# A change to a kernel

A Trainium2 kernel in raw Bass. Each change is traced through the code before it is run; then its result is given, and at the end why.

## The inputs

The reference program's inputs, by name, type and shape:

~~~text
x: float32 [8, 512, 32, 32]
L0_conv_Wq: float32 [512, 512]
L0_conv_bq: float32 [512]
L0_conv_Wk: float32 [512, 512]
L0_conv_bk: float32 [512]
L0_conv_Wv: float32 [512, 512]
L0_conv_bv: float32 [512]
L1_conv_weight: float32 [512, 512, 3, 3]
L1_conv_bias: float32 [512]
L1_conv_mask_weight: float32 [512]
L1_conv_filter: float32 [512, 1]
~~~

## The kernel

This version passes the check below. Parts that the changes do not touch are left out, as marked.

~~~python
from contextlib import ExitStack
import concourse.bass as bass
from concourse import mybir
F32 = mybir.dt.float32
F16 = mybir.dt.float16
I32 = mybir.dt.int32
ALU = mybir.AluOpType
ACT = mybir.ActivationFunctionType
AX = mybir.AxisListType
P = 128
B, C, HW = 8, 512, 32
S = HW * HW
NC = C // P
HALF = 512
TOK = 128
D = 64
SEG = C // D
HPI = S // TOK
HPH = HALF // TOK
GRP = 16
WSCALE = 256.0
EPS = 1e-5
ROUND = 12582912.0
MAGIC = float(0x5F3759DF)
UNITS = SEG
MAX_QUOTA = [2, 3, 3, 3, 3, 2, 0, 0]
C_ID, C_GRP, C_ONE, C_ROWI, C_ROWP, C_COLI, C_COLP, C_END = 0, 128, 256, 320, 354, 388, 424, 460
UC = 192
UNIT_SLOTS = (1, 2, 4, 5)
UQ = B * len(UNIT_SLOTS)
PAIRS = B // 2
K8 = 2 * NC
PW = HW + 2
TJ = HW // 4
BLK = PW * (TJ + 1)
RK = 4 * BLK
NPOS = 6
U_AT = (0, 2, 3, 4, 5, 1)
VN = K8 * PW * TJ
B_Q, B_K, B_CONV, B_MASKW, B_FILT = 0, 4, 8, 12, 16
class Count:
    def __init__(self, per):
        self.n, self.per, self.i, self.entry = 0, per, None, 0
    def loop(self, i):
        self.i, self.entry = i, self.n
    def done(self, passes):
        assert self.n - self.entry == self.per, (self.n - self.entry, self.per)
        self.i, self.n = None, self.entry + self.per * passes
    def value(self):
        return self.n if self.i is None else self.i * self.per + self.n
def bank_turn(n, period, banks=3):
    left = (0, 4, 2)[period % banks]
    def bank_of(k):
        k %= period
        return k % banks if k < period - left else (k - period) % 2
    return bank_of(n), next(d for d in range(1, period) if bank_of(n - d) == bank_of(n))
def ring_items(u, nxt, prev, v_units, stat):
    first = sum(MAX_QUOTA[:u])
    tiles = [("max", first + k) for k in range(MAX_QUOTA[u])] if nxt else []
    at = {"a": tiles[0:1], "b": tiles[1:2], "c": tiles[2:]}
    at["d"] = [("value", u // 2)] if v_units and u % 2 else []
    if nxt and u == UNITS - 2:
        at["d"].append(("shift", 0))
# ... lines 64 to 67 left out
    if prev == "direct":
        at["d"] = [x for x in at["d"] if x[0] != "den"]
    return at
def stat_units(s, more):
    if more:
        return (4, 6) if s == 1 else ()
    return (3, 5) if s == 3 else ()
def den_direct(s, more):
    return not more and s >= HPH
FIRST_ORDER = (0, 2, 1, 3)
def build(nc, x, wqT, wkT, wvT, chan, bv, wcu, const, out):
    x_img = x.rearrange("b (c p) s -> b p c s", p=P)
    out_img = out.rearrange("b (c p) s -> b p c s", p=P)
    x1 = nc.dram_tensor("x1_scratch", (B, C, S), F32, kind="Internal").ap()
    u_dram = nc.dram_tensor("u_scratch", (P, NPOS * 2, UQ * UC), F16, kind="Internal").ap()
    u_unit = u_dram.rearrange("p a (q n) -> q p a n", n=UC)
    x1_pair = x1.rearrange("(g i) (c p) s -> g c p i s", p=P, i=2)
    out_pair = out.rearrange("(g i) (c p) s -> g c p i s", p=P, i=2)
    recip_row = nc.dram_tensor("recip_scratch", (2, 512), F32, kind="Internal").ap()
    x1_img = x1.rearrange("b (c p) s -> b p c s", p=P)
    top = ExitStack()
    with top:
        def sem(name):
            return top.enter_context(nc.semaphore(name))
        def sb(stack, name, shape, dt):
            return stack.enter_context(nc.sbuf_tensor(name, shape, dt))
        cst = sb(top, "cst", [P, C_END], F32)
        prm = sb(top, "prm", [P, 20], F32)
        bn = sb(top, "bn", [P, K8, 2, 6], F32)
        mv = sb(top, "mv", [P, K8, 2], F32)
        gmv = sb(top, "gmv", [P, K8, 2], F32)
        dm = sb(top, "dm", [P, K8], F32)
        ve = sb(top, "ve", [P, K8], F32)
        nt = sb(top, "nt", [P, 2, K8], F32)
        rstd = sb(top, "rstd", [P, K8], F32)
        nbias = sb(top, "nbias", [P, K8], F32)
        mxy = sb(top, "mxy", [P, 4, K8], F32)
        mwf = sb(top, "mwf", [P, NC], F32)
        ident = cst[:, C_ID:C_ID + P]
        grp = cst[:, C_GRP:C_GRP + P]
        ones = cst[:, C_ONE:C_ONE + D]
        bank = [top.enter_context(nc.psum_tensor(f"bank{k}", [P, 512], F32)) for k in range(8)]
        sc_bank = bank[0:3]
        v_ring = bank[3:6]
        pv_bank = bank[6]
        qk_bank = bank[7]
        s_const = sem("const_loaded")
        s_stat = sem("stat_step")
        s_passed = sem("passed")
        s1 = {n: sem(n) for n in (
            "w_loaded0", "w_loaded1", "w_hi_done", "w_split", "x_loaded", "x_first0", "x_first1", "x_first2",
            "x_first3", "xr_loaded0", "xr_loaded1", "kb_clear", "xn_ready", "xn_hi", "xn_split",
            "qk_ready", "qk_out", "qk_full", "qk_split", "qk_moved", "ring_full", "ring_free",
            "min_done", "shift_sent", "shift_row", "scores_full", "exp_done", "pv_done", "sum0", "sum1",
            "u_in", "u_act", "u_pool",
            "u_out0", "u_out1", "u_out2", "den_full", "pv_out", "den_out", "den_in", "recip_done", "recip_out", "recip_in", "o_done", "resid_done", "x1_stored", "value_out")}
        def statistics(dve, signal, step, cols):
            def chain(ins):
                ins.then_inc(signal, 1)
                step.n += 1
            def sync():
                dve.wait_ge(signal, step.value())
            def moments(k, half, src):
                chain(dve.bn_stats(bn[:, k, half], src))
            def aggregate():
                sync()
                dve.sem_inc(s_passed, 1)
                for k in range(cols):
                    chain(dve.bn_aggr(mv[:, k], bn[:, k]))
            def centre(src, release):
                chain(dve.tensor_copy(gmv[:, 0:cols].rearrange("p c k -> p (c k)"), src[:, 0:2 * cols]))
                sync()
                dve.sem_inc(release, 1)
                chain(dve.tensor_tensor(dm[:, 0:cols], mv[:, 0:cols, 0], gmv[:, 0:cols, 0], ALU.subtract))
                sync()
                chain(dve.tensor_tensor(dm[:, 0:cols], dm[:, 0:cols], dm[:, 0:cols], ALU.mult))
            def finish(src, release):
                v, t0, t1, rs = ve[:, 0:cols], nt[:, 0, 0:cols], nt[:, 1, 0:cols], rstd[:, 0:cols]
                chain(dve.scalar_tensor_tensor(out=v, in0=src[:, 0:cols], scalar=EPS, in1=gmv[:, 0:cols, 1],
                                               op0=ALU.add, op1=ALU.add))
                sync()
                dve.sem_inc(release, 1)
                chain(dve.tensor_scalar(t0.bitcast(I32), v.bitcast(I32), 1, None, ALU.logical_shift_right))
                sync()
                chain(dve.tensor_scalar(rs.bitcast(I32), t0.bitcast(I32), -1.0, MAGIC, ALU.mult, ALU.add))
                for _ in range(4):
                    sync()
                    chain(dve.tensor_tensor(t0, rs, rs, ALU.mult))
                    sync()
                    chain(dve.scalar_tensor_tensor(out=t1, in0=t0, scalar=-0.5, in1=v,
                                                   op0=ALU.mult, op1=ALU.mult))
                    sync()
                    chain(dve.scalar_tensor_tensor(out=rs, in0=t1, scalar=1.5, in1=rs,
                                                   op0=ALU.add, op1=ALU.mult))
                sync()
                chain(dve.scalar_tensor_tensor(out=nbias[:, 0:cols], in0=gmv[:, 0:cols, 0], scalar=-1.0, in1=rs,
                                               op0=ALU.mult, op1=ALU.mult))
            return moments, aggregate, centre, finish
        def stat_steps(cols):
            return 2 * cols, 3 * cols, 3 * cols + 3, 3 * cols + 3 + 3 + 12 + 1
        _, STAT_AGG, STAT_DEV, STAT_STEPS = stat_steps(NC)
        S2_MOM, S2_AGG, S2_DEV, S2_STEPS = stat_steps(K8)
        def statistics_sum(pe, dst, k, cols):
            if k == 0:
                return pe.matmul(dst[:, 0:2 * cols], grp, mv[:, 0:cols].rearrange("p c k -> p (c k)"),
                                 start=True, stop=True)
            return pe.matmul(dst[:, 0:cols], grp, dm[:, 0:cols], start=True, stop=True)
        st1 = ExitStack()
        xs = sb(st1, "xs", [P, NC, HALF], F32)
        w_hi = sb(st1, "w_hi", [P, 3, NC, C], F16)
        w_lo = sb(st1, "w_lo", [P, 3, NC, C], F16)
        xn32 = sb(st1, "xn32", [P, HALF], F32)
        xn_hi = sb(st1, "xn_hi", [P, 2, NC, HALF], F16)
        xn_lo = sb(st1, "xn_lo", [P, 2, NC, HALF], F16)
        bv_row = sb(st1, "bv_row", [P, C], F32)
        qk_hi = sb(st1, "qk_hi", [P, 2, NC, HALF], F16)
        qk_lo = sb(st1, "qk_lo", [P, 2, NC, HALF], F16)
        qk32 = sb(st1, "qk32", [P, 2, HALF], F32)
        val, xr, k_a, q_a, k_b, q_b = ([] for _ in range(6))
        for half in range(2):
            if half == 1:
                u_g = sb(st1, "u_g", [P, 3, UC], F32)
                u_t = sb(st1, "u_t", [P, 2, UC], F32)
                u_w = [sb(st1, f"u_w{n}", [P, 2, 2, UC], F16) for n in range(3)]
            own = [(val, "val", [P, HPH, C], F32), (xr, "xr", [P, NC, HALF], F32)] + [
                (v, name, [P, SEG, HALF], F16) for v, name in ((k_a, "k_a"), (q_a, "q_a"), (k_b, "k_b"), (q_b, "q_b"))]
            for v, name, shape, dt in own if half == 0 else own[2:] + own[:2]:
                v.append(sb(st1, f"{name}{half}", shape, dt))
        prob = sb(st1, "prob", [P, 8, 512], F32)
        psum_acc = sb(st1, "prob_sum", [P, 2, 2, 512], F32)
        nmax = sb(st1, "nmax", [P, SEG, 2], F32)
        nmin = sb(st1, "nmin", [P, SEG], F32)
        shift = sb(st1, "shift", [SEG, 2, TOK], F16)
        pv_sb = sb(st1, "pv_sb", [P, 512], F32)
        den_sb = sb(st1, "den_sb", [P, 512], F32)
        den_col = sb(st1, "den_col", [P, 8], F32)
        recip_col = sb(st1, "recip_col", [P, 8], F32)
        q_av, q_bv = ([v[half][:].rearrange("p (j e) t -> p e j t", e=2) for half in range(2)] for v in (q_a, q_b))
        stage = prob[:].rearrange("p (a k) n -> p a k n", a=2)
        PER_RING = HPI * (16 + 1 + 1) + 2 * HPH + 2
        def tokens(s):
            return s // HPH, slice((s % HPH) * TOK, (s % HPH + 1) * TOK)
        st1.close()
        st2 = top.enter_context(ExitStack())
        tile2 = [sb(st2, f"tile2_{n}", [P, 2, S], F32) for n in range(2)]
        r_mem = sb(st2, "r_mem", [P, K8 * RK + TJ + 1], F32)
# ... lines 214 to 227 left out
        NV, NU = len(v_ring2), len(u_slab)
# ... lines 229 to 232 left out
        QR = K8 * PW
        d_of = [r_left[:, 3 * QR - 1:4 * QR - 1, 0:TJ]] + [r_row[:, q * QR:(q + 1) * QR, 0:TJ] for q in range(4)] \
            + [r_row[:, 0:QR, 1:TJ + 1]]
        rows, cols, wrow, wcol = (tab_mem[:, k] for k in range(4))
        rows, wrow = rows[:, :, 0:PW], wrow[:, :, 0:PW]
        mask_v = [v[:, 0:RK].rearrange("p (q n) -> p q n", q=4) for v in (t_a, t_b)]
        def v_view(v):
            return v.rearrange("p (k h w) -> p k h w", k=K8, h=PW)
        def v_rows(v):
            return v.rearrange("p (r w) -> p r w", w=TJ)
        s2 = {n: sem(n) for n in (
            "u_loaded0", "u_loaded1", "u_loaded2", "u_loaded3", "u_used", "tile_in0", "tile_in1", "stat2_step",
            "sum2_full", "sum2_free", "pad_clear", "mask_step", "tables", "r_normed", "mask_out", "mask_used",
            "relu_done", "v_step", "v_made", "v_cast", "v_split", "conv_full", "free0", "free1", "y_step",
            "final_done", "res_in0", "res_in1", "y_stored0", "y_stored1", "tile_stored0", "tile_stored1")}
        def bank_at(pos, co):
            return bank[4 * (pos % 2) + co]
        def free_sem(pos):
            return s2[f"free{pos % 2}"]
        def freed(pair, pos, co):
            return 12 * pair + 4 * (pos // 2) + co + 1
        block = top.enter_context(nc.Block())
        @block.sync
        def _(sp):
# ... lines 257 to 268 left out
            sp.sem_inc(s1["xr_loaded0"], 16)
# ... lines 270 to 282 left out
            def send_shift(h, s):
                half, tok = tokens(s)
                sp.wait_ge(s1["shift_sent"], h + 1)
                sp.dma_start(q_b[half][D:D + 1, :, tok], shift[:, s % 2]).then_inc(s1["shift_row"], 16)
            def send_sums(h):
                sp.wait_ge(s1["den_out"], h + 1)
                for e in range(2):
                    sp.dma_start(den_col[e * D:(e + 1) * D], den_sb[e * D:e * D + 1].rearrange("a (p n) -> a p n", n=8))\
                        .then_inc(s1["den_in"], 16)
                sp.wait_ge(s1["recip_done"], h + 1)
                sp.dma_start(recip_row.rearrange("e (p n) -> (e p) n", n=8), recip_col[:]).then_inc(s1["recip_out"], 16)
                sp.wait_ge(s1["recip_out"], 16 * (h + 1))
                for e in range(2):
                    sp.dma_start(den_sb[e * D:(e + 1) * D], recip_row[e].partition_broadcast(D))\
                        .then_inc(s1["recip_in"], 16)
            def store_x1(t, img, half):
                sp.wait_ge(s1["resid_done"], 1 + 4 * (t + 1))
                sp.sem_inc(s_passed, 1)
                sp.dma_start(x1_img[img][:, :, half * HALF:(half + 1) * HALF], xr[half][:]).then_inc(s1["x1_stored"], 16)
            def load_unit(q):
                sp.wait_ge(s1["u_pool"], 9 * q + 8)
                sp.dma_start(u_g[:], wcu[q]).then_inc(s1["u_in"], 16)
            def store_unit(q, n):
                sp.wait_ge(s1["u_pool"], 9 + 9 * q + (1, 5, 9)[n])
                sp.dma_start(u_unit[q][:, 4 * n:4 * n + 4], u_w[n][:].rearrange("p a l n -> p (a l) n")).then_inc(s1[f"u_out{n}"], 16)
            def load_x(img, n):
                if n == 0:
                    sp.wait_ge(s1["xn_hi"], 8 * img)
                if n in (1, 2):
                    sp.wait_ge(s_stat, img * STAT_STEPS + NC * n)
                if n == 3:
                    sp.wait_ge(s1["xn_hi"], 8 * img + 4)
                half = n % 2
                sp.dma_start(xs[:], x_img[img][:, :, half * HALF:(half + 1) * HALF]).then_inc(s1["x_loaded"], 16)
            def load_tile(pair, n):
                if n < 2 and pair > 0:
                    sp.wait_ge(s2["r_normed"], K8 * (pair - 1) + 2 * (n + 3))
                if 2 <= n < 6:
                    place = FIRST_ORDER.index(n - 2) if pair == 0 else n - 2
                    sp.wait_ge(s2["stat2_step"], S2_STEPS * pair + 4 * (place + 1))
                if n >= 6:
                    sp.wait_ge(s2["r_normed"], K8 * pair + 2 * (n - 5))
                sp.dma_start(tile2[n % 2][:], x1_pair[pair, n % 4]).then_inc(s2[f"tile_in{n % 2}"], 16)
            def load_slab(n):
                at, ky = U_AT[n // 3 % NPOS], n % 3
                if n >= NU:
                    m = n - NU
                    if m % 3 == 2:
                        sp.wait_ge(s2["conv_full"], NC * (m // 3 + 1))
                    else:
                        sp.wait_ge(s2["u_used"], 2 * (m // 3) + m % 3 + 1)
                sp.dma_start(u_slab[n % NU][:].rearrange("p l c n -> p l (c n)"),
                             u_dram[:, 2 * at:2 * at + 2, ky * NC * C:(ky + 1) * NC * C]).then_inc(s2[f"u_loaded{n % NU}"], 16)
            def slot(img, s, prev=True, nxt=True, more=True, ahead=True):
# ... lines 337 to 371 left out
                if s == 0 and not ahead:
                    sp.wait_ge(s1["xn_hi"], 8 * B)
                    sp.wait_ge(s1["x1_stored"], 16 + 16 * 4)
                    load_tile(0, 0)
# ... lines 376 to 398 left out
            for n in range(3):
                sp.sem_inc(s1[f"u_out{n}"], 16)
            sp.wait_ge(s1["kb_clear"], 6)
            move_qk(0, 0, 0, first=True)
            move_qk(1, 0, 0, first=True)
# ... lines 404 to 424 left out
            def load_res(pair, co):
                if pair == PAIRS - 1 and co >= 2:
                    sp.wait_ge(s2["r_normed"], K8 * pair + 2 * (co + 1))
                    sp.dma_start(tile2[co % 2][:], x1_pair[pair, co]).then_inc(s2[f"res_in{co % 2}"], 16)
                    return
                uses = 2 * pair + co // 2
                if uses > 0:
                    sp.wait_ge(s2[f"y_stored{co % 2}"], 16 * uses)
                sp.dma_start(res[co % 2][:], x1_pair[pair, co]).then_inc(s2[f"res_in{co % 2}"], 16)
            def store_out(pair, co):
                sp.wait_ge(s2["final_done"], NC * pair + co + 1)
                if pair == PAIRS - 1 and co >= 2:
                    sp.dma_start(out_pair[pair, co], tile2[co % 2][:]).then_inc(s2[f"tile_stored{co % 2}"], 16)
                else:
                    sp.dma_start(out_pair[pair, co], res[co % 2][:]).then_inc(s2[f"y_stored{co % 2}"], 16)
# ... lines 440 to 480 left out
        def _(pe):
            ring = Count(PER_RING)
            def take():
                b, ago = bank_turn(ring.n, PER_RING)
                if ring.n >= ago:
                    pe.wait_ge(s1["ring_free"], ring.value() + 3 - ago)
                dst = v_ring[b]
                ring.n += 1
                return dst
            def stat_item(img, k):
                dst = take()
                pe.wait_ge(s_stat, img * STAT_STEPS + (STAT_AGG, STAT_DEV)[k])
                statistics_sum(pe, dst, k, NC).then_inc(s1["ring_full"], 1)
            def first_pair_stat(k):
                dst = take()
                pe.wait_ge(s2["stat2_step"], (S2_AGG, S2_DEV)[k])
                statistics_sum(pe, dst, k, K8).then_inc(s1["ring_full"], 1)
            def project_qk(t, half, which, j, first=False):
                w = 1 - which
                pe.wait_ge(s1["xn_split"], 2 + 4 * (t + 1))
                dst = qk_bank
                if first:
# ... lines 503 to 513 left out
            def project_value(t, half, g):
                pe.wait_ge(s1["xn_split"], 2 + 4 * (t + 1))
                dst = take()
                steps = [(a, b, c) for c in range(NC) for a, b in
                         ((xn_hi, w_hi), (xn_hi, w_lo), (xn_lo, w_hi))]
                for n, (a, b, c) in enumerate(steps):
                    mm = pe.matmul(dst[:], a[:, half, c, g * TOK:(g + 1) * TOK], b[:, 2, c],
                                   start=(n == 0), stop=(n == len(steps) - 1))
                mm.then_inc(s1["ring_full"], 1)
            def max_tile(s, m):
                half, tok = tokens(s)
                dst = take()
                pe.matmul(dst[:].rearrange("p (k t) -> p k t", t=TOK), q_a[half][:, m // 2, tok],
                          k_a[half][:, 4 * (m % 2):4 * (m % 2) + 4, tok],
                          start=True, stop=True).then_inc(s1["ring_full"], 1)
            def shift_item(h):
                dst = take()
                pe.wait_ge(s1["min_done"], h + 1)
                pe.matmul(dst[0:SEG, 0:TOK], nmin[:], ident, start=True, stop=True).then_inc(s1["ring_full"], 1)
            def den_item(h, par):
                dst = take()
                pe.wait_ge(s1["sum0"], 7 + 7 * (h + 1))
                pe.matmul(dst[0:D, :], ones, psum_acc[:, par, 0], start=True, stop=True)
                pe.wait_ge(s1["sum1"], 7 + 7 * (h + 1))
                pe.matmul(dst[D:P, :], ones, psum_acc[:, par, 1], start=True, stop=True).then_inc(s1["ring_full"], 1)
            def scores(h, s, u, part):
                half, tok = tokens(s)
                k_op, q_op = ((k_a, q_av), (k_b, q_bv))[part]
                for e in range(2):
                    b, ago = bank_turn(s * 16 + u * 2 + e, 16 * HPI)
                    if part == 0:
                        pe.wait_ge(s1["exp_done"], 16 * h + 2 * u + e + 5 - ago)
                    mm = pe.matmul(sc_bank[b][:].rearrange("p (j t) -> p j t", t=TOK), k_op[half][:, u, tok],
                                   q_op[half][:, e, :, tok], start=(part == 0), stop=(part == 1))
                    if part == 1:
                        mm.then_inc(s1["scores_full"], 1)
# ... lines 550 to 568 left out
            def weigh_pair(h, s, n, direct=False):
                weigh(h, s, 2 * n, direct)
                weigh(h, s, 2 * n + 1, direct)
# ... lines 572 to 638 left out
            def group_sum(pair, k):
                pe.wait_ge(s2["stat2_step"], S2_STEPS * pair + (S2_AGG, S2_DEV)[k])
                pe.wait_ge(free_sem(k), freed(pair - 1, k, NC - 1))
                statistics_sum(pe, bank_at(k, NC - 1), k, K8).then_inc(s2["sum2_full"], 1)
            def filter_rows(pair, pos, ky, co):
                g = NPOS * pair + pos
                slab = u_slab[(3 * g + ky) % NU]
                image = v_view(v_ring2[g % NV][:, 0]), v_view(v_ring2[g % NV][:, 1])
                for n, (c, l, v) in enumerate((c, l, v) for c in range(NC) for l, v in ((0, 0), (0, 1), (1, 0))):
                    mm = pe.matmul(bank_at(pos, co)[:].rearrange("p (i n) -> p i n", i=2),
                                   slab[:, l, c, co * P:(co + 1) * P],
                                   image[v][:, 2 * c:2 * c + 2, ky:ky + HW].rearrange("p i h w -> p i (h w)"),
                                   start=(ky == 0 and n == 0), stop=(ky == 2 and n == 3 * NC - 1))
                return mm
            def bank_wait(pair, pos, co):
                g = NPOS * pair + pos
                if g >= 2:
                    pe.wait_ge(free_sem(pos), 4 * (g // 2 - 1) + co + 1)
                if co == NC - 1 and pos in (2, 3) and pair < PAIRS - 1:
                    pe.wait_ge(s2["sum2_free"], 2 * pair + pos - 1)
                if g == 0 and co == NC - 1:
                    pe.wait_ge(s1["den_out"], B * HPI)
                if g == 1 and co == 0:
                    pe.wait_ge(s1["pv_out"], B * HPI + 1)
# ... lines 663 to 687 left out
        def _(act):
            def normed(img, half, c, first=False):
                k = 4 * half + c
                act.wait_ge(s_stat, (img + 1) * STAT_STEPS)
                dst = xn32
                if first:
                    dst = psum_acc[:, c // 2, c % 2]
                    if half == 1:
                        act.wait_ge(s1["xn_split"], k - 1)
                    src = xs[:, c] if half else xr[0][:, c]
                else:
                    act.wait_ge(s1["x_loaded"], 64 * img - 16 * (1 - half))
                    act.wait_ge(s1["xn_split"], img * 8 + k + 2)
                    src = xs[:, c]
                act.activation(dst[:], src, ACT.Identity,
                               bias=nbias[:, c:c + 1], scale=rstd[:, c:c + 1]).then_inc(s1["xn_ready"], 1)
                act.activation(xn_hi[:, half, c], src, ACT.Identity,
                               bias=nbias[:, c:c + 1], scale=rstd[:, c:c + 1]).then_inc(s1["xn_hi"], 1)
            def qk_evacuate(t, which, j, first=False):
                act.wait_ge(s1["qk_ready"], 8 * t + 4 * which + j + 1)
                act.wait_ge(s1["qk_split"], 8 * t + 4 * which + j + 1)
                col = (B_K, B_Q)[which] + j
                src = pv_bank if first and j % 2 else qk_bank
                act.activation(qk32[:, j % 2], src[:], ACT.Identity, bias=prm[:, col:col + 1],
                               scale=1.0 / WSCALE).then_inc(s1["qk_full"], 1)
                if j == 0 and not first:
                    act.wait_ge(s1["qk_moved"], 192 * t)
                act.activation(qk_hi[:, which, j], src[:], ACT.Identity, bias=prm[:, col:col + 1],
                               scale=1.0 / WSCALE).then_inc(s1["qk_out"], 1)
            def exp_tile(h, s, u, e, added=True):
                act.wait_ge(s1["scores_full"], 16 * h + 2 * u + e + 1)
                act.wait_ge(s1["pv_done"], 16 * h + 2 * u + e + 1)
                if added:
                    act.wait_ge(s1[f"sum{e}"], 7 * h + (u + 4 if u < 4 else 7 + max(u - 4, 1)))
                act.activation(prob[:, (2 * u + e) % 8], sc_bank[bank_turn(s * 16 + 2 * u + e, 16 * HPI)[0]][:], ACT.Exp,
                               scale=float(D) ** -0.5).then_inc(s1["exp_done"], 1)
            def evacuate_pv(h):
                act.wait_ge(s1["pv_done"], 8 + 16 * (h + 1))
                act.wait_ge(s1["o_done"], h + 1)
                act.activation(pv_sb[:], pv_bank[:], ACT.Copy).then_inc(s1["pv_out"], 1)
            def unit_first(q):
                act.wait_ge(s1["u_in"], 16 * q + 16)
                act.activation(u_g[:], u_g[:], ACT.Copy, scale=WSCALE).then_inc(s1["u_act"], 1)
                act.wait_ge(s1["u_out0"], 16 * q + 16)
                act.wait_ge(s1["u_act"], 6 * q + 1)
                act.activation(u_w[0][:, :, 0], u_g[:, 0:2], ACT.Copy).then_inc(s1["u_act"], 1)
            def unit_second(q):
                act.wait_ge(s1["u_out1"], 16 * q + 16)
                act.wait_ge(s1["u_pool"], 9 + 9 * q + 4)
                act.activation(u_w[1][:, :, 0], u_t[:], ACT.Copy).then_inc(s1["u_act"], 1)
                act.activation(u_g[:, 2], u_g[:, 2], ACT.Copy, scale=2.0).then_inc(s1["u_act"], 1)
                act.activation(u_g[:, 1], u_g[:, 1], ACT.Copy, scale=4.0).then_inc(s1["u_act"], 1)
            def unit_third(q):
                act.wait_ge(s1["u_out2"], 16 * q + 16)
                act.wait_ge(s1["u_pool"], 9 + 9 * q + 8)
                act.activation(u_w[2][:, :, 0], u_t[:], ACT.Copy).then_inc(s1["u_act"], 1)
            def norm_tile(pair, n):
                c, i = n // 2, n % 2
                act.wait_ge(s2[f"tile_in{c % 2}"], 16 * (4 * pair + 2 + c // 2 + 1))
                act.activation(r_k[:, n, :, 1:HW + 1, 0:TJ].rearrange("p q h w -> p h w q"),
                               tile2[c % 2][:, i].rearrange("p (h w q) -> p h w q", h=HW, q=4),
                               ACT.Identity, bias=nbias[:, n:n + 1], scale=rstd[:, n:n + 1])\
                    .then_inc(s2["r_normed"], 1)
            def relu(pair, n):
                act.wait_ge(s2["mask_used"], K8 * pair + n + 1)
                v = r_flat[:, n]
                act.activation(v, v, ACT.Relu).then_inc(s2["relu_done"], 1)
            def cast_v(g):
                act.wait_ge(s2["v_made"], g + 1)
                if g >= NV:
                    act.wait_ge(s2["conv_full"], NC * (g - NV + 1))
                act.activation(v_ring2[g % NV][:, 0], v32[:], ACT.Copy).then_inc(s2["v_cast"], 1)
            def evacuate_first(pair, pos, co):
                g = NPOS * pair + pos
                act.wait_ge(s2["conv_full"], NC * g + co + 1)
                if pair > 0:
                    act.wait_ge(s2["final_done"], NC * (pair - 1) + co + 1)
                act.activation(y[:, co, pos], bank_at(pos, co)[:], ACT.Copy,
                               scale=(1.0 / 1024, -1.0 / 1536, 0.0, 1.0 / 6144)[pos]).then_inc(free_sem(pos), 1)
            def slot(img, s, prev=True, more=True):
# ... lines 768 to 770 left out
                for u in range(UNITS):
# ... lines 772 to 788 left out
                    if not more:
                        if s == 3 and u >= 6 or s == 4 and u in (0, 1, 3, 4, 6, 7):
                            if s == 3 and u == 6:
                                act.wait_ge(s2["stat2_step"], S2_STEPS)
                                act.wait_ge(s2["pad_clear"], 3)
                            norm_tile(0, u - 6 if s == 3 else (2, 3, 0, 4, 5, 0, 6, 7)[u])
# ... lines 795 to 829 left out
            for pair in range(PAIRS):
# ... lines 831 to 839 left out
                if more:
                    act.wait_ge(s2["stat2_step"], S2_STEPS * (pair + 2))
                    act.wait_ge(s2["v_made"], g + 6)
                    for n in range(K8):
# ... lines 844 to 852 left out
        def _(pool):
            def add_tile(h, s, kc):
                pool.wait_ge(s1["exp_done"], 4 + 16 * h + 2 * kc + 2)
                acc = psum_acc[:, s % 2, 1]
                pool.wait_ge(s1["sum1"], 7 + 7 * h + kc - 1)
                in0 = prob[:, 1] if kc == 1 else acc
                nc.gpsimd.tensor_tensor(acc, in0, prob[:, (2 * kc + 1) % 8], ALU.add).then_inc(s1["sum1"], 1)
            def divide(h):
                pool.wait_ge(s1["pv_out"], 1 + h + 1)
                pool.wait_ge(s1["recip_in"], 32 * (h + 1))
                nc.gpsimd.tensor_tensor(den_sb[:], pv_sb[:], den_sb[:], ALU.mult).then_inc(s1["o_done"], 1)
            def residual(h, s):
                half, tok = tokens(s)
                pool.wait_ge(s1["o_done"], 1 + h + 1)
                o_v = den_sb[:].rearrange("p (j t) -> p j t", t=TOK)
                nc.gpsimd.tensor_tensor(xr[half][:, :, tok], xr[half][:, :, tok], o_v, ALU.add)\
                    .then_inc(s1["resid_done"], 1)
            def unit_first(q):
                pool.wait_ge(s1["u_act"], 6 * q + 2)
                nc.gpsimd.tensor_tensor(u_w[0][:, :, 1], u_g[:, 0:2], u_w[0][:, :, 0], ALU.subtract)\
                    .then_inc(s1["u_pool"], 1)
                nc.gpsimd.tensor_tensor(u_t[:, 0], u_g[:, 0], u_g[:, 1], ALU.add).then_inc(s1["u_pool"], 1)
                pool.wait_ge(s1["u_pool"], 9 * q + 9 + 2)
                nc.gpsimd.tensor_tensor(u_t[:, 1], u_t[:, 0], u_g[:, 2], ALU.subtract).then_inc(s1["u_pool"], 1)
                nc.gpsimd.tensor_tensor(u_t[:, 0], u_t[:, 0], u_g[:, 2], ALU.add).then_inc(s1["u_pool"], 1)
            def unit_second(q):
                pool.wait_ge(s1["u_act"], 6 * q + 5)
                nc.gpsimd.tensor_tensor(u_w[1][:, :, 1], u_t[:], u_w[1][:, :, 0], ALU.subtract)\
                    .then_inc(s1["u_pool"], 1)
                nc.gpsimd.tensor_tensor(u_g[:, 0], u_g[:, 0], u_g[:, 1], ALU.add).then_inc(s1["u_pool"], 1)
                pool.wait_ge(s1["u_pool"], 9 * q + 9 + 6)
                nc.gpsimd.tensor_tensor(u_t[:, 1], u_g[:, 0], u_g[:, 2], ALU.subtract).then_inc(s1["u_pool"], 1)
                nc.gpsimd.tensor_tensor(u_t[:, 0], u_g[:, 0], u_g[:, 2], ALU.add).then_inc(s1["u_pool"], 1)
            def unit_third(q):
                pool.wait_ge(s1["u_act"], 6 * q + 6)
                nc.gpsimd.tensor_tensor(u_w[2][:, :, 1], u_t[:], u_w[2][:, :, 0], ALU.subtract)\
                    .then_inc(s1["u_pool"], 1)
            def mask_tile(pair, n):
                if n == 0:
                    pool.wait_ge(s2["tables"], pair + 1)
                    if pair > 0:
                        pool.wait_ge(s2["v_made"], NPOS * pair)
                if n >= 2:
                    pool.wait_ge(s2["mask_used"], K8 * pair + n - 1)
                wide = [P, 4, PW, TJ + 1]
                nc.gpsimd.tensor_tensor(
                    mask_v[n % 2].rearrange("p q (h w) -> p q h w", h=PW), wrow[:, n].unsqueeze(1).unsqueeze(3).broadcast_to(wide),
                    wcol[:, n].rearrange("p (q w) -> p q w", q=4).unsqueeze(2).broadcast_to(wide), ALU.subtract)\
                    .then_inc(s2["mask_out"], 1)
            def slot(img, s, prev=True, more=True):
                h = img * HPI + s
                for u in range(UNITS):
                    if not more:
                        if s == 3 and u == 4:
                            pool.wait_ge(s1["qk_moved"], 192 * 2 * B)
                            pool.wait_ge(s1["value_out"], B * HPI)
                            nc.gpsimd.memset(r_row[:, :, TJ:TJ + 1], 0.0).then_inc(s2["pad_clear"], 1)
                            nc.gpsimd.memset(r_blk[:, :, 0:TJ], 0.0).then_inc(s2["pad_clear"], 1)
                            nc.gpsimd.memset(r_blk[:, :, BLK - TJ - 1:BLK - 1], 0.0).then_inc(s2["pad_clear"], 1)
                        if s == 5 and u >= 5:
                            mask_tile(0, u - 5)
                        if s == 6 and u < 5:
                            mask_tile(0, u + 3)
                    if u == 0 and prev and not den_direct(s - 1, more):
                        add_tile(h - 1, (s - 1) % HPI, SEG - 1)
                    if u >= 2 and not den_direct(s, more):
                        add_tile(h, s, u - 1)
                    if u == 6 and prev:
                        divide(h - 1)
                    if u == 7 and prev:
                        if s % HPH == 1:
                            pool.wait_ge(s1[f"xr_loaded{s // HPH}"], 16 * (img + 1))
                        residual(h - 1, (s - 1) % HPI)
                    if s in UNIT_SLOTS:
                        q = len(UNIT_SLOTS) * img + UNIT_SLOTS.index(s)
                        if u == 3:
                            unit_first(q)
                        if u == 5:
                            unit_second(q)
                        if u == 7:
                            unit_third(q)
            for half in range(2):
                nc.gpsimd.memset(k_b[half][D:P], 0.0).then_inc(s1["kb_clear"], 1)
                nc.gpsimd.memset(q_b[half][D:P], 0.0).then_inc(s1["kb_clear"], 1)
            pool.wait_ge(s1["kb_clear"], 4)
            for half in range(2):
                nc.gpsimd.memset(k_b[half][D:D + 1], 8.0).then_inc(s1["kb_clear"], 1)
            pool.sem_inc(s1["sum1"], 7)
            pool.sem_inc(s1["u_pool"], 9)
            pool.sem_inc(s1["resid_done"], 1)
            slot(0, 0, prev=False)
            with pool.Fori(0, B - 2) as i:
                for s in range(1, HPI):
                    slot(i, s)
                slot(i + 1, 0)
            for s in range(1, HPI):
                slot(B - 2, s)
            slot(B - 1, 0)
            for s in range(1, HPI):
                slot(B - 1, s, more=False)
            divide(B * HPI - 1)
            residual(B * HPI - 1, HPI - 1)
            for pair in range(1, PAIRS):
                for n in range(K8):
                    mask_tile(pair, n)
        @block.vector
        def _(dve):
            ring = Count(PER_RING)
            step = Count(STAT_STEPS)
            def item():
                dve.wait_ge(s1["ring_full"], ring.value() + 1)
                src = v_ring[bank_turn(ring.n, PER_RING)[0]]
                ring.n += 1
                return src
            step2 = Count(0)
            moments, aggregate, centre, finish = statistics(dve, s_stat, step, NC)
            moments2, aggregate2, centre2, finish2 = statistics(dve, s2["stat2_step"], step2, K8)
            def split_norm(img, half, c, first=False):
                src = psum_acc[:, c // 2, c % 2] if first else xn32[:]
                k = 4 * half + c
                dve.wait_ge(s1["xn_ready"], img * 8 + k + 1)
                dve.wait_ge(s1["xn_hi"], img * 8 + k + 1)
                dve.tensor_tensor(xn_lo[:, half, c], src, xn_hi[:, half, c], ALU.subtract)\
                    .then_inc(s1["xn_split"], 1)
            def split_qk(t, which, j):
                n = 8 * t + 4 * which + j
                dve.wait_ge(s1["qk_full"], n + 1)
                dve.wait_ge(s1["qk_out"], 1 + n + 1)
                dve.tensor_tensor(qk_lo[:, which, j], qk32[:, j % 2], qk_hi[:, which, j], ALU.subtract)\
                    .then_inc(s1["qk_split"], 1)
            def add_tile(h, s, kc):
                dve.wait_ge(s1["exp_done"], 4 + 16 * h + 2 * kc + 1)
                acc = psum_acc[:, s % 2, 0]
                dve.wait_ge(s1["sum0"], 7 + 7 * h + kc - 1)
                in0 = prob[:, 0] if kc == 1 else acc
                dve.tensor_tensor(acc, in0, prob[:, (2 * kc) % 8], ALU.add).then_inc(s1["sum0"], 1)
            def max_item(h, m):
                src = item()
                if m == 0:
                    dve.wait_ge(s1["min_done"], h)
                dve.tensor_reduce(nmax[:, m // 2, m % 2:m % 2 + 1], src[:], AX.X, ALU.max, negate=True)\
                    .then_inc(s1["ring_free"], 1)
                if m == 15:
                    dve.wait_ge(s1["ring_free"], 2 + ring.value())
                    dve.tensor_tensor(nmin[:], nmax[:, :, 0], nmax[:, :, 1], ALU.min).then_inc(s1["min_done"], 1)
            def shift_item(h, s):
                src = item()
                if s > 0:
                    dve.wait_ge(s1["shift_row"], 16 * (h - 1))
                dve.tensor_scalar(shift[:, s % 2], src[0:SEG, 0:TOK], 0.125, None, ALU.mult)\
                    .then_inc(s1["shift_sent"], 1)
                dve.wait_ge(s1["shift_sent"], h + 1)
                dve.sem_inc(s1["ring_free"], 1)
            def value_item(h, half, g):
                src = item()
                dve.scalar_tensor_tensor(out=val[half][:, g], in0=src[:], scalar=1.0 / WSCALE, in1=bv_row[:],
                                         op0=ALU.mult, op1=ALU.add).then_inc(s1["value_out"], 1)
                dve.wait_ge(s1["value_out"], h + 1)
                dve.sem_inc(s1["ring_free"], 1)
            def den_item(h):
                src = item()
                dve.wait_ge(s1["resid_done"], h + 1)
                dve.tensor_copy(den_sb[:], src[:]).then_inc(s1["den_out"], 1)
                dve.wait_ge(s1["den_out"], h + 1)
                dve.sem_inc(s1["ring_free"], 1)
            def den_from_bank(h):
                dve.wait_ge(s1["den_full"], h - (B * HPI - HPH) + 1)
                dve.wait_ge(s1["resid_done"], h + 1)
                dve.tensor_copy(den_sb[:], qk_bank[:]).then_inc(s1["den_out"], 1)
            def invert_sums(h):
                dve.wait_ge(s1["den_in"], 32 * (h + 1))
                dve.wait_ge(s1["resid_done"], h + 1)
                dve.reciprocal(recip_col[:], den_col[:]).then_inc(s1["recip_done"], 1)
            def stat_item(img, k):
                src = item()
                (centre, finish)[k](src, s1["ring_free"])
            def first_pair_stat(k):
                src = item()
                (centre2, finish2)[k](src, s1["ring_free"])
# ... lines 1032 to 1034 left out
            def chain(ins):
                ins.then_inc(s2["mask_step"], 1)
                mstep.n += 1
            def sync():
                dve.wait_ge(s2["mask_step"], mstep.n)
            def tile_moments(pair, c):
                dve.wait_ge(s2[f"tile_in{c % 2}"], 16 * (4 * pair + c // 2 + 1))
                for i in range(2):
                    for half in range(2):
                        moments2(2 * c + i, half, tile2[c % 2][:, i, half * HALF:(half + 1) * HALF])
            def group_sum(pair, k):
                dve.wait_ge(s2["sum2_full"], 2 * (pair - 1) + k + 1)
                (centre2, finish2)[k](bank_at(k, NC - 1), s2["sum2_free"])
            def table(lo, n):
                return cst[:, lo:lo + n].unsqueeze(1).broadcast_to([P, K8, n])
            def over(v, n):
                return v.unsqueeze(2).broadcast_to([P, K8, n])
            def sums(pair, n):
                dve.wait_ge(s2["r_normed"], K8 * pair + n + 1)
                chain(dve.tensor_reduce(rows[:, n], r_k[:, n].rearrange("p q h w -> p h q w"), AX.XY, ALU.add))
                chain(dve.tensor_reduce(cols[:, n].rearrange("p (q w) -> p q w", q=4),
                                        r_k[:, n].rearrange("p q h w -> p q w h"), AX.X, ALU.add))
# ... lines 1057 to 1094 left out
            def mask_tile(pair, n):
                dve.wait_ge(s2["mask_out"], K8 * pair + n + 1)
                v = r_flat[:, n]
                dve.scalar_tensor_tensor(out=v, in0=mask_v[n % 2], scalar=-1.0, in1=v,
                                         op0=ALU.max, op1=ALU.mult).then_inc(s2["mask_used"], 1)
            def v_chain(ins):
                ins.then_inc(s2["v_step"], 1)
                vstep.n += 1
            def blend(out, a, f, b):
                return dve.scalar_tensor_tensor(out=v_rows(out), in0=a, scalar=f, in1=b, op0=ALU.mult, op1=ALU.add)
# ... lines 1105 to 1131 left out
            def split_v(pair, pos):
                g = NPOS * pair + pos
                v = v_ring2[g % NV]
                dve.wait_ge(s2["v_cast"], g + 1)
                dve.wait_ge(s2["v_made"], g + 1)
                dve.tensor_tensor(v[:, 1], v32[:], v[:, 0], ALU.subtract).then_inc(s2["v_split"], 1)
            def y_chain(ins):
                ins.then_inc(s2["y_step"], 1)
                ystep.n += 1
            def y_sync():
                dve.wait_ge(s2["y_step"], ystep.n)
            def add_m(out, m, f, other):
                return dve.scalar_tensor_tensor(out=out, in0=m, scalar=f, in1=other, op0=ALU.mult, op1=ALU.add)
# ... lines 1145 to 1171 left out
            def final(pair, co):
                own = tile2[co % 2] if pair == PAIRS - 1 and co >= 2 else res[co % 2]
                v = own[:].rearrange("p i (n k) -> p (i n) k", k=4)
                dve.wait_ge(free_sem(5), freed(pair, 5, co))
                dve.wait_ge(s2[f"res_in{co % 2}"], 16 * (2 * pair + co // 2 + 1))
                dve.scalar_tensor_tensor(out=v, in0=y[:, co].rearrange("p k n -> p n k"),
                                         scalar=prm[:, B_CONV + co:B_CONV + co + 1], in1=v,
                                         op0=ALU.add, op1=ALU.add).then_inc(s2["final_done"], 1)
            def slot(img, s, prev=True, nxt=True, more=True, ahead=True):
                h = img * HPI + s
# ... lines 1182 to 1268 left out
            for n, k in enumerate((1, 0, 2)):
                dve.wait_ge(s1[f"w_loaded{n % 2}"], 16 * (n // 2 + 1))
                hi, lo = (t_[:, k].rearrange("p c n -> p (c n)") for t_ in (w_hi, w_lo))
                src = stage[:, n % 2].rearrange("p c n -> p (c n)")
                dve.tensor_scalar(hi, src, WSCALE, None, ALU.mult).then_inc(s1["w_hi_done"], 1)
                dve.wait_ge(s1["w_hi_done"], n + 1)
                dve.scalar_tensor_tensor(out=lo, in0=src, scalar=WSCALE, in1=hi,
                                         op0=ALU.mult, op1=ALU.subtract).then_inc(s1["w_split"], 1)
                if n == 0:
                    for c in range(NC):
# ... lines 1279 to 1358 left out
_INS = ["x", "wqT", "wkT", "wvT", "chan", "bv", "wcu", "const"]
# ... lines 1360 to 1372 left out
def kernel(**inputs):
# ... lines 1374 to 1392 left out
    args = [nc.dram_tensor(k, arrays[k].shape, mybir.dt.from_np(arrays[k].dtype), kind="ExternalInput").ap()
            for k in _INS]
    out = nc.dram_tensor("out", (B, C, S), F32, kind="ExternalOutput").ap()
# ... lines 1396 to 1399 left out
~~~

## The check

Each version is built for the chip and then run in the instruction-level simulator with its race detector on. The run must end, and the outputs must be finite and agree with the reference within bounds. A version can fail by a data race, a semaphore race, a deadlock, NaN or inf, wrong values, a read of memory that it has not written, or a refusal by the build. The simulator fills memory that was never written with NaN and refuses most reads of bytes that still belong to an earlier tile. The race detector takes semaphore waits and drains, with what follows from them, as order. Queue order serves between TensorE's matmuls and transposes, except in the row-tile case below; on another engine it does not order a compute instruction's write after an earlier compute instruction's read, whatever the distance. It also counts as data races, when nothing orders them, two engines on one PSUM bank and 32-partition quadrant, reads included; two matmuls from different row tiles of one tiling mode into one bank and quadrant; and two Pool instructions in which different Q7 cores both read or both write the same 16 partitions, the cores being counted from each operand's start partition. A wait on an engine's compute instruction covers its earlier compute instructions. Most reads of SBUF or PSUM bytes last written under another tensor's name are refused, padding included.

## Change 1, to the kernel above

~~~diff
--- before.py
+++ after.py
@@ -21,7 +21,7 @@
 WSCALE = 256.0
 EPS = 1e-5
 ROUND = 12582912.0
-MAGIC = float(0x5F3759DF)
+ROOT_STEPS = 7
 UNITS = SEG
 MAX_QUOTA = [2, 3, 3, 3, 3, 2, 0, 0]
 C_ID, C_GRP, C_ONE, C_ROWI, C_ROWP, C_COLI, C_COLP, C_END = 0, 128, 256, 320, 354, 388, 424, 460
@@ -142,31 +142,34 @@
                 sync()
                 chain(dve.tensor_tensor(dm[:, 0:cols], dm[:, 0:cols], dm[:, 0:cols], ALU.mult))
             def finish(src, release):
-                v, t0, t1, rs = ve[:, 0:cols], nt[:, 0, 0:cols], nt[:, 1, 0:cols], rstd[:, 0:cols]
-                chain(dve.scalar_tensor_tensor(out=v, in0=src[:, 0:cols], scalar=EPS, in1=gmv[:, 0:cols, 1],
+                chain(dve.scalar_tensor_tensor(out=ve[:, 0:cols], in0=src[:, 0:cols], scalar=EPS, in1=gmv[:, 0:cols, 1],
                                                op0=ALU.add, op1=ALU.add))
                 sync()
                 dve.sem_inc(release, 1)
-                chain(dve.tensor_scalar(t0.bitcast(I32), v.bitcast(I32), 1, None, ALU.logical_shift_right))
-                sync()
-                chain(dve.tensor_scalar(rs.bitcast(I32), t0.bitcast(I32), -1.0, MAGIC, ALU.mult, ALU.add))
-                for _ in range(4):
-                    sync()
-                    chain(dve.tensor_tensor(t0, rs, rs, ALU.mult))
-                    sync()
-                    chain(dve.scalar_tensor_tensor(out=t1, in0=t0, scalar=-0.5, in1=v,
-                                                   op0=ALU.mult, op1=ALU.mult))
-                    sync()
-                    chain(dve.scalar_tensor_tensor(out=rs, in0=t1, scalar=1.5, in1=rs,
-                                                   op0=ALU.add, op1=ALU.mult))
-                sync()
-                chain(dve.scalar_tensor_tensor(out=nbias[:, 0:cols], in0=gmv[:, 0:cols, 0], scalar=-1.0, in1=rs,
-                                               op0=ALU.mult, op1=ALU.mult))
+                step.n += ROOT_STEPS
             return moments, aggregate, centre, finish
         def stat_steps(cols):
-            return 2 * cols, 3 * cols, 3 * cols + 3, 3 * cols + 3 + 3 + 12 + 1
+            return 2 * cols, 3 * cols, 3 * cols + 3, 3 * cols + 3 + 1 + ROOT_STEPS
         _, STAT_AGG, STAT_DEV, STAT_STEPS = stat_steps(NC)
         S2_MOM, S2_AGG, S2_DEV, S2_STEPS = stat_steps(K8)
+        def root(signal, start, cols):
+            g = nc.gpsimd
+            v, t, rs, nb = ve[:, 0:cols], nt[:, 0, 0:cols], rstd[:, 0:cols], nbias[:, 0:cols]
+            done = start - ROOT_STEPS
+            g.wait_ge(signal, done)
+            g.tensor_scalar(rs, v, -0.5, None, ALU.pow).then_inc(signal, 1)
+            g.wait_ge(signal, done + 1)
+            g.tensor_tensor(t, rs, rs, ALU.mult).then_inc(signal, 1)
+            g.wait_ge(signal, done + 2)
+            g.tensor_tensor(t, t, v, ALU.mult).then_inc(signal, 1)
+            g.wait_ge(signal, done + 3)
+            g.tensor_scalar(t, t, -0.5, 1.5, ALU.mult, ALU.add).then_inc(signal, 1)
+            g.wait_ge(signal, done + 4)
+            g.tensor_tensor(rs, rs, t, ALU.mult).then_inc(signal, 1)
+            g.wait_ge(signal, done + 5)
+            g.tensor_tensor(nb, gmv[:, 0:cols, 0], rs, ALU.mult).then_inc(signal, 1)
+            g.wait_ge(signal, done + 6)
+            g.tensor_scalar(nb, nb, -1.0, None, ALU.mult).then_inc(signal, 1)
         def statistics_sum(pe, dst, k, cols):
             if k == 0:
                 return pe.matmul(dst[:, 0:2 * cols], grp, mv[:, 0:cols].rearrange("p c k -> p (c k)"),
@@ -931,9 +934,15 @@
                             unit_second(q)
                         if u == 7:
                             unit_third(q)
+                    if s == 1 and u == 6 and more:
+                        root(s_stat, (img + 2) * STAT_STEPS, NC)
+                    if s == 3 and u == 5 and not more:
+                        root(s2["stat2_step"], S2_STEPS, K8)
             for half in range(2):
                 nc.gpsimd.memset(k_b[half][D:P], 0.0).then_inc(s1["kb_clear"], 1)
                 nc.gpsimd.memset(q_b[half][D:P], 0.0).then_inc(s1["kb_clear"], 1)
+                if half == 0:
+                    root(s_stat, STAT_STEPS, NC)
             pool.wait_ge(s1["kb_clear"], 4)
             for half in range(2):
                 nc.gpsimd.memset(k_b[half][D:D + 1], 8.0).then_inc(s1["kb_clear"], 1)
@@ -953,6 +962,7 @@
             divide(B * HPI - 1)
             residual(B * HPI - 1, HPI - 1)
             for pair in range(1, PAIRS):
+                root(s2["stat2_step"], S2_STEPS * (pair + 1), K8)
                 for n in range(K8):
                     mask_tile(pair, n)
         @block.vector
~~~

### Trace

1. The diff, hunk by hunk.
 - Constants: `MAGIC` goes and `ROOT_STEPS = 7` comes.
 - `finish`: the DVE keeps only the `ve` write, one `sync()` and the release. The shift, the magic subtraction, the Newton rounds and the `nbias` write go. `step.n += ROOT_STEPS` replaces their count.
 - `stat_steps`: the last entry becomes `3 * cols + 3 + 1 + ROOT_STEPS`.
 - `root`: new, seven GpSimd instructions over `ve`, `nt[:, 0]`, `rstd`, `gmv` and `nbias`, each incrementing `signal`.
 - Pool `slot`: a `root` at s=1, u=6 (more) and one at s=3, u=5 (not more).
 - Pool prelude: a `root` after the half 0 memsets. Stage 2: a `root` before each pair's masks.

2. Counts. `aggregate` ends at 3·cols and `centre` chains 3. `finish` now chains 1, and `root` increments 7 times: power, square, times v, affine, times t, `nb`, negate. With cols=4 this gives 12+3+1+7 = 23 = STAT_STEPS; with cols=8 it gives 24+3+8 = 35 = S2_STEPS. `step.n += ROOT_STEPS` makes the per-pass assertion of `Count` see 23. `start - ROOT_STEPS` is 16 for image 0, exactly the value after the `ve` write, so the numbers agree.

3. Which images get a root? The prelude serves image 0 with `start` 23. `slot(img, 1)` uses `(img + 2) * STAT_STEPS`, that is image img+1. The loop gives img 0 to 5, so images 1 to 6, and `slot(B - 2, s)` with s=1 gives image 7 at 8·23 = 184. `slot(i + 1, 0)` and `slot(0, 0)` have s=0 and add none. `slot(B - 1, s, more=False)` gives pair 0 at 35. The last loop gives pairs 1 to 3 at 70, 105 and 140. Each set is served once, with none skipped.

4. Can a DVE increment meet a Pool wait inside the root? `s_stat` now has two incrementing engines, and `moments` chains without a wait on `s_stat`. Take image 1: its `bn_stats` reads `xs`, filled by `load_x(1, 0)`, which does `sp.wait_ge(s1["xn_hi"], 8 * img)`, that is 8. All eight `normed(0, ...)` begin with `act.wait_ge(s_stat, (img + 1) * STAT_STEPS)`, that is 23, which only the seventh Pool increment reaches. The later `load_x` calls with n=1 and n=2 follow on the same queue, with `s_stat` thresholds beyond it (23+4, 23+8). For image 7 the values are 56 and 161. The DVE cannot count into the root.

5. The same question for `stat2_step`. Pair 1's moments need `tile_in`; `load_tile(1, 0)` waits `r_normed` at 6 and n=1 waits 8. `norm_tile(0, ...)` follows `act.wait_ge(s2["stat2_step"], S2_STEPS)`, that is 35. For later pairs the ACT waits `S2_STEPS * (pair + 2)` before normalising. At the last pair, 140 precedes its norms and no moments follow. PE thresholds lie below the same set's root range, so no wait there counts that set's Pool increments.

6. Are the shared buffers ordered? RAW: Pool reads `ve` and `gmv` after waiting at `done`, which the DVE's `ve` instruction reaches, with its earlier instructions covered. WAR on `rstd` and `nbias`: the ACT reads for image img all end before `xn_hi` reaches 8(img+1), which gates the load behind image img+1's moments, and so Pool's wait. In stage 2 `load_tile(pair+1, 1)` waits for all 8 `r_normed`. Crossing to pair 0, `sp.wait_ge(s1["xn_hi"], 8 * B)` stands before `load_tile(0, 0)`. Within one semaphore, the DVE's next write of `gmv` and `ve` follows `sync()` on values that include the 7. These orders hold.

7. Within the root: `rs` is written, then a wait for done+1; `t` from rs·rs, then done+2; `t` in place, then done+3; the affine, then done+4; `rs` in place, then done+5; `nb`, then done+6; the negation. Every read and overwrite has its predecessor waited for. The Trainium skill's GPSIMD page warns that consecutive Pool instructions are no barrier between cores; here waits stand between them, and all operands start at partition 0. The adjacent memsets touch other tensors.

8. Does the removal of the DVE syncs lose order elsewhere? The retained `sync()` after the `ve` write covers every earlier DVE instruction, and the removed instructions were the only ones after it. ACT's wait for 23 still covers the DVE's earlier work through Pool's wait. `nt[:, 1]` has no reader left in the printed code.

9. Could Pool stop the others? At s=1, u=6 Pool has done `add_tile` up to kc=5, `unit_second` and `divide(h - 1)`. It then waits for the DVE's `finish`, which `stat_units` puts at u=6. ACT's exp at u=7, e=1 needs `sum1` at 7h+10, which is kc=3; the next slot's u=0 needs 7h+11, kc=4, and u=1 needs kc=5. Only the next slot's u=2 needs kc=6, well past the statistics item. The residual at u=7 is needed by `den_item(h)` in the following slot. For s=3 the `pad_clear` memsets are at u=4, before the root at u=5; `norm_tile(0, 0)` is at u=6. No cycle appears; the full DVE, PE and ACT slot bodies are left out.

10. The prelude: Pool holds `kb_clear` at 2 until the image 0 statistics come. SP waits `kb_clear` 6 before `move_qk`, which needs projections that need normalised x anyway. `sum1`, `u_pool` and `resid_done` seeds come later, but their consumers are exponentials, units, denominators and the `x1` stores. The statistics use `grp`, the ring and x loads. The exact SP load lines are left out.

11. Legality and value. All operands are SBUF fp32, so the PSUM ban does not bite: `src` is still read by the DVE in `finish`. `ALU.pow` by -0.5 on variance plus EPS has a positive base; one Newton step r(1.5 - 0.5 v r²) follows, and `nb` = -(mean·rs). The formula matches the old one. The Trainium skill does not say whether GpSimd `tensor_scalar` takes `pow`; this is the remaining build risk. `MAGIC` is not used in any printed line after the change.

12. Weighing: no certain fault was found. The riskiest access is Pool's write of `rstd` and its shared count on `s_stat`; `sp.wait_ge(s1["xn_hi"], 8 * img)` together with `act.wait_ge(s_stat, (img + 1) * STAT_STEPS)` closes it. Residual risk is a refusal of `pow`, then a hang through unseen slot order. The forecast is a pass.

Verdict before the run: it passes the check (chance of passing: 77 in 100).

### Result

The version was refused by the build.

~~~text
AssertionError: tensor_scalar on nc.gpsimd: op0=pow and op1=bypass must each be one of bypass, add, subtract, mult, max, min, is_equal, is_gt, is_ge, is_le, is_lt, the Pool engine's TENSOR_SCALAR op set (neuron-cc: NCC_IXCG966 "Instruction engine check failed (Pool)"; a bit-vector op pair is a Vector-engine-only form there, NCC_IBIR766). not_equal and the bit-vector ops run on nc.vector.tensor_scalar; divide, pow, mod and abs_max on neither engine's tensor_scalar
  line 1406, in kernel: build(nc, *args, out)
  line 855, in build: @block.gpsimd
  line 945, in _: root(s_stat, STAT_STEPS, NC)
  line 160, in root: g.tensor_scalar(rs, v, -0.5, None, ALU.pow).then_inc(signal, 1)
~~~

## Trying a fix

Step 11 named this risk: `pow` is outside the Pool engine's `tensor_scalar` set, so `root` is refused at line 160, called from line 945. A repair needs a seed from `mult` and `add` on the float's bits, more Newton rounds, and a matching `ROOT_STEPS`, with the work still on Pool.

~~~diff
--- before.py
+++ after.py
@@ -22,5 +22,6 @@
 EPS = 1e-5
 ROUND = 12582912.0
-ROOT_STEPS = 7
+MAGIC = float(0x5F3759DF)
+ROOT_STEPS = 19
 UNITS = SEG
 MAX_QUOTA = [2, 3, 3, 3, 3, 2, 0, 0]
@@ -158,16 +159,17 @@
             done = start - ROOT_STEPS
             g.wait_ge(signal, done)
-            g.tensor_scalar(rs, v, -0.5, None, ALU.pow).then_inc(signal, 1)
-            g.wait_ge(signal, done + 1)
-            g.tensor_tensor(t, rs, rs, ALU.mult).then_inc(signal, 1)
-            g.wait_ge(signal, done + 2)
-            g.tensor_tensor(t, t, v, ALU.mult).then_inc(signal, 1)
-            g.wait_ge(signal, done + 3)
-            g.tensor_scalar(t, t, -0.5, 1.5, ALU.mult, ALU.add).then_inc(signal, 1)
-            g.wait_ge(signal, done + 4)
-            g.tensor_tensor(rs, rs, t, ALU.mult).then_inc(signal, 1)
-            g.wait_ge(signal, done + 5)
+            g.tensor_scalar(rs.bitcast(I32), v.bitcast(I32), -0.5, MAGIC, ALU.mult, ALU.add).then_inc(signal, 1)
+            for r in range(4):
+                g.wait_ge(signal, done + 4 * r + 1)
+                g.tensor_tensor(t, rs, rs, ALU.mult).then_inc(signal, 1)
+                g.wait_ge(signal, done + 4 * r + 2)
+                g.tensor_tensor(t, t, v, ALU.mult).then_inc(signal, 1)
+                g.wait_ge(signal, done + 4 * r + 3)
+                g.tensor_scalar(t, t, -0.5, 1.5, ALU.mult, ALU.add).then_inc(signal, 1)
+                g.wait_ge(signal, done + 4 * r + 4)
+                g.tensor_tensor(rs, rs, t, ALU.mult).then_inc(signal, 1)
+            g.wait_ge(signal, done + 17)
             g.tensor_tensor(nb, gmv[:, 0:cols, 0], rs, ALU.mult).then_inc(signal, 1)
-            g.wait_ge(signal, done + 6)
+            g.wait_ge(signal, done + 18)
             g.tensor_scalar(nb, nb, -1.0, None, ALU.mult).then_inc(signal, 1)
         def statistics_sum(pe, dst, k, cols):
@@ -942,6 +944,4 @@
                 nc.gpsimd.memset(k_b[half][D:P], 0.0).then_inc(s1["kb_clear"], 1)
                 nc.gpsimd.memset(q_b[half][D:P], 0.0).then_inc(s1["kb_clear"], 1)
-                if half == 0:
-                    root(s_stat, STAT_STEPS, NC)
             pool.wait_ge(s1["kb_clear"], 4)
             for half in range(2):
@@ -950,4 +950,6 @@
             pool.sem_inc(s1["u_pool"], 9)
             pool.sem_inc(s1["resid_done"], 1)
+            pool.wait_ge(s1["kb_clear"], 6)
+            root(s_stat, STAT_STEPS, NC)
             slot(0, 0, prev=False)
             with pool.Fori(0, B - 2) as i:
~~~

The seed uses only listed operations, and 1 + 16 + 2 increments match `ROOT_STEPS`. The refusal also hid a second hazard: memsets starting at partition 64 beside a root starting at 0 put different Q7 cores on the same partitions. The first root now follows all memsets and a wait for `kb_clear` 6. Remaining risks are the int32 arithmetic on Pool and left-out lines that may fix the order or the counts; a pass is likely. Chance of passing: 83 in 100.

The patched version passed the check.

The run confirms, in the simulator and not on a chip, that the build accepts `root` without `pow` and that 19 steps fit the counts. The patch cures the refusal and keeps the root on Pool. "A repair needs a seed from `mult` and `add`" is too strong: the message leaves the bit-vector ops to `nc.vector`, so the DVE could still make the seed and leave the rounds to Pool. The move behind `kb_clear` 6 was not tested alone; it gives up the first root's place between the memsets.

## Why change 1 failed

The deciding rule comes from the message: an engine's `tensor_scalar` has its own op set, and Pool's does not hold `pow`. The message puts `pow` on neither engine's `tensor_scalar`, so the same line on `nc.vector` would not be accepted either: the new op is the fault, not the move to Pool alone. Before the change the DVE made the seed with `ALU.logical_shift_right`, a form the Vector engine takes, then `mult` and `add`, and no printed line used a power. The old seed and rounds thus never met the Pool limit.

On a chip. The build refuses this version, so no program exists and nothing reaches a chip.

The trace in hindsight. Step 12 went wrong. Step 11 named the deciding instruction and left the build's answer open, yet step 12 ranked it as residual risk and forecast a pass. The new line itself showed a power op, which no printed line used before, placed on Pool `tensor_scalar`, a form no printed line of the passing kernel uses, so nothing printed vouched for it.

Step 7 was false on another place: "The adjacent memsets touch other tensors" does not close them. `k_b[half][D:P]` and `q_b[half][D:P]` start at partition 64, so core 0 writes partitions 64 to 79, which core 4 writes in `root`. The wait on `s_stat` before `root` does not cover the half 0 memsets, and no wait follows the last `nb` write before the half 1 memsets. By the check's stated rule that is likely a data race, though no run showed it. The patched version closes it by placing the first `root` after all six memsets and `pool.wait_ge(s1["kb_clear"], 6)`. The counts in step 2 hold.

To carry over. When arithmetic moves to another engine or takes a new op, check each op against the op set of that exact instruction form on that engine before weighing schedules. On Pool, then compare start partitions with the Pool instructions that no wait separates from it, even on other tensors.
